# A change to a kernel

A Trainium2 kernel in raw Bass. Each change is traced through the code before it is run; then its result is given, and at the end why.

## The inputs

From the reference program:

~~~python
kernel_name = 'mk_adj_preln_d2_adj_r2_819f32'
~~~

The reference program's inputs, by name, type and shape:

~~~text
x: float32 [3327, 256]
adj: float32 [3327, 3327]
L0_gnn_W1: float32 [256, 64]
L0_gnn_W2: float32 [64, 64]
L0_gnn_W3: float32 [256, 64]
L0_gnn_U1: float32 [2, 256, 256]
L0_gnn_U2: float32 [2, 256, 256]
L0_gnn_U3: float32 [2, 256, 256]
L0_gnn_gamma: float32 [256]
L0_gnn_beta: float32 [256]
L1_gnn_weight: float32 [256, 256]
L1_gnn_bias: float32 [256]
L1_gnn_node_w: float32 [256, 1]
L1_gnn_edge_w: float32 [256, 256]
~~~

## The kernel

This version passes the check below. Parts that the changes do not touch are left out, as marked.

~~~python
from contextlib import ExitStack
import numpy as np
import concourse.bass as bass
from concourse import mybir
ALU = mybir.AluOpType
ACT = mybir.ActivationFunctionType
F32 = mybir.dt.float32
F16 = mybir.dt.float16
BF16 = mybir.dt.bfloat16
AX = mybir.AxisListType
P = 128
N = 3327
NT = -(-N // P)
NPAD = NT * P
D = 256
DA = 64
KC = D // P
HALF = NT // 2
CH = 512
NCH = -(-N // CH)
NPAIR = NT // 2
GRP = 4
# ... lines 23 to 34 stand in the diff
    def start(self, base):
        self.base, self.n = base, 0
    def link(self, ins):
        self.n += 1
        ins.then_inc(self.sem, 1)
        self.eng.wait_ge(self.sem, self.base + self.n)
def chunk_width(c):
    return min(CH, N - c * CH)
def group_blocks(q):
    return range(GRP * q, min(GRP * q + GRP, NT))
def program(nc, x, adjT, adjR, W1T, W2, W3, U1, U2, U3, gamma, beta, weight, bias, node_w, edge_w, ident_in, out):
    with ExitStack() as ctx:
        def scratch(name, shape):
            return nc.dram_tensor(name, shape, F32, kind="Internal").ap()
        h_d = scratch("h_d", (NT, P, D))
        sx_d = [scratch(f"sx{s}_d", (NT, P, D * (s + 1))) for s in range(2)]
        xa_d = [scratch(f"xa{s}_d", (NT, P, D)) for s in range(2)]
# ... lines 52 to 65 stand in the diff
        csum = sb("csum", [P, NT], F32)
        def spread(stat):
            return stat.unsqueeze(2).to_broadcast([P, NT, D])
        def normalize(own, act_in, act_out, v, sq, mean, var, root, inv, tmp):
            own.link(nc.vector.tensor_reduce(mean[:], v[:], AX.X, ALU.add))
            own.link(nc.vector.tensor_scalar(mean[:], mean[:], 1.0 / D, None, ALU.mult))
            nc.vector.tensor_tensor(v[:], v[:], spread(mean[:]), ALU.subtract).then_inc(act_in, 1)
            own.eng.wait_ge(act_in, 1)
            own.eng.wait_ge(act_out, 1)
# ... lines 75 to 89 left out
        with ExitStack() as l0:
            sb0 = sb_in(l0)
            qs = sb0("qs", [P, NPAD], F16)
            kh2 = sb0("kh2", [P, NPAD], F16)
            kl2 = sb0("kl2", [P, NPAD], F16)
            wq2 = sb0("wq2", [P, KC, P], F32)
# ... lines 96 to 116 stand in the diff
            hth = sb1("hth", [P, KC, NPAD], F16)
            htl = sb1("htl", [P, KC, NPAD], F16)
            sup = sb1("sup", [P, NT, 2 * D], F16)
            natt = sb1("natt", [P, NT], F32)
            phase_mid(nc, sem, psum, sb_in, locals())
# ... lines 122 to 133 stand in the diff
        w2 = sb("w2", [DA, DA], F32)
        sq = sb("sq", [P, NT, D], F32)
        mean, var, root, inv, tmp = (sb(n, [P, NT], F32) for n in ("mean0", "var0", "root0", "inv0", "tmp0"))
        loaded, consts, own_dve = sem("h_loaded"), sem("h_consts"), sem("h_own_dve")
        var_ready, root_ready = sem("h_var_ready"), sem("h_root_ready")
        h_ready, h_stored = sem("h_ready"), sem("h_stored")
        w12_done, w12_ready = sem("h_w12_done"), sem("h_w12_ready")
        xt_done, xt_ready = sem("h_xt_done"), sem("h_xt_ready")
        qk_done, q_high, k_high, qk_taken = sem("h_qk_done"), sem("h_q_high"), sem("h_k_high"), sem("h_qk_taken")
        block = c.enter_context(nc.Block())
        @block.sync
        def _(sp):
            sp.dma_start(xs[:], x).then_inc(loaded, 16)
            sp.dma_start(ident[:], ident_in).then_inc(loaded, 16)
# ... lines 148 to 150 left out
                sp.dma_start(wk2[:, :, half * DA:(half + 1) * DA],
                             W3.rearrange("(c p) n -> p c n", p=P)).then_inc(loaded, 16)
# ... lines 153 to 184 stand in the diff
                    dve.wait_ge(q_high, t + 1)
                    own.link(nc.vector.tensor_tensor(qs[DA:P, cols], psum[3][DA:P, 0:P], q16[DA:P, 0, :], ALU.subtract))
                    nc.vector.tensor_copy(qs[0:DA, cols], q16[0:DA, 0, :]).then_inc(qk_taken, 1)
        @block.scalar
        def _(act):
            act.wait_ge(w12_done, 1)
            for half in range(2):
                nc.scalar.activation(wq2[:, :, half * DA:(half + 1) * DA],
                                     psum[0][:, 0:KC * DA].rearrange("p (c n) -> p c n", c=KC), ACT.Copy).then_inc(w12_ready, 1)
            env["square_and_root"](act, var_ready, root_ready, xs, sq, var, root)
            act.sem_inc(qk_taken, 1)
# ... lines 196 to 202 stand in the diff
                    act.wait_ge(qk_taken, 1 + t)
                    nc.scalar.activation(q16[:, 0, :], psum[3][:, 0:P], ACT.Copy).then_inc(q_high, 1)
        @block.tensor
        def _(pe):
            pe.wait_ge(loaded, 96)
            for k in range(KC):
                last = nc.tensor.matmul(psum[0][:, k * DA:(k + 1) * DA], w1t[:, k * P:(k + 1) * P], w2[:], start=True, stop=True)
# ... lines 210 to 222 stand in the diff
                    for w, bank in ((wk2, 2), (wq2, 3)):
# ... lines 224 to 456 stand in the diff
        sb = sb_in(c)
# ... lines 458 to 464 stand in the diff
        loaded, own_dve, own_sp = sem("b_loaded"), sem("b_own_dve"), sem("b_scales")
        t_in = [sem("b_tin0"), sem("b_tin1")]
        xt_done, xt_ready = sem("b_xt_done"), sem("b_xt_ready")
        qk_done, q_high, k_high, uz_done, z_ready, z_stored = (sem("b_" + n) for n in (
# ... lines 469 to 471 left out
        def _(sp):
# ... lines 473 to 475 left out
            with sp.Fori(0, NPAIR) as m:
                for u in range(2):
                    t = 2 * m + u
                    sp.wait_ge(z_ready, 1 + 2 * m)
                    for n, dram in enumerate((sx_d[0], xa_d[0], h_d)):
                        sp.dma_start(tin[:, u, n, :], dram[bass.ds(t, 1)].rearrange("a p d -> p (a d)")).then_inc(t_in[u], 16)
        @block.vector
        def _(dve):
            own = Own(dve, own_dve)
            own.link(nc.vector.tensor_scalar(csum[:], csum[:], 1.0, None, ALU.add))
            own.link(nc.vector.tensor_scalar(csum[:], csum[:], 1e-12, None, ALU.max))
# ... lines 487 to 493 stand in the diff
                    own.start(5 + PER * t)
# ... lines 495 to 507 stand in the diff
                    nc.vector.tensor_tensor(qs[DA:P, cols], psum[3][DA:P, 0:P], q16[DA:P, :], ALU.subtract)
                    nc.vector.tensor_copy(qs[0:DA, cols], q16[0:DA, :])
# ... lines 510 to 514 left out
                    nc.vector.scalar_tensor_tensor(out=z[:, u], in0=psum[4][:, D:2 * D], scalar=cinv[:, t1], in1=z[:, u],
                                                   op0=ALU.mult, op1=ALU.add).then_inc(z_ready, 1)
# ... lines 517 to 532 left out
        def _(pe):
# ... lines 534 to 537 left out
            with pe.Fori(0, NPAIR) as m:
                for u in range(2):
# ... lines 540 to 542 left out
                    for n in range(2):
                        for k in range(KC):
                            b = n * KC + k
                            last = nc.tensor.transpose(psum[1][:, b * P:(b + 1) * P], tin[:, u, n, k * P:(k + 1) * P], ident[:])
# ... lines 547 to 549 left out
                    for w, bank in ((wk2, 2), (wq2, 3)):
                        for k in range(KC):
                            last = nc.tensor.matmul(psum[bank][:, 0:P], w[:, k, :], xT[:, u, KC + k, :], start=(k == 0), stop=(k == KC - 1))
# ... lines 553 to 555 left out
                    for k in range(KC):
                        last = nc.tensor.matmul(psum[5][:, 0:D], xT[:, u, KC + k, :], u3[:, k, :], start=(k == 0), stop=(k == KC - 1))
                    last.then_inc(uz_done, 1)
def flat(ap):
    return ap.rearrange("p a d -> p (a d)")
def phase_mid(nc, sem, psum, sb_in, env):
    U1, U2, U3 = env["U1"], env["U2"], env["U3"]
    ident, z_d, x1_d = env["ident"], env["z_d"], env["x1_d"]
    sx_d, xa_d, rinv, cinv = (env[n] for n in ("sx_d", "xa_d", "rinv", "cinv"))
    hth, htl, sup, natt = (env[n] for n in ("hth", "htl", "sup", "natt"))
    with ExitStack() as c:
        sb = sb_in(c)
# ... lines 568 to 577 left out
        tin = sb("m_tin", [P, 2, 4, D], F32)
# ... lines 579 to 584 left out
        loaded, own_dve = sem("m_loaded"), sem("m_own_dve")
        t_in = [sem("m_tin0"), sem("m_tin1")]
        xt_done, xt_ready, uz_done, y_ready = (sem("m_" + n) for n in ("xt_done", "xt_ready", "uz_done", "y_ready"))
# ... lines 588 to 731 left out
    ident, adjR, x1_d, out = env["ident"], env["adjR"], env["x1_d"], env["out"]
    hth, htl, sup, natt = (env[n] for n in ("hth", "htl", "sup", "natt"))
    psL, psT, psA = psum[0:2], psum[2:4], psum[4:6]
    with ExitStack() as c:
        sb = sb_in(c)
# ... lines 737 to 740 left out
        wh = sb("e_wh", [P, 2, CH], F16)
        wl = sb("e_wl", [P, 2, CH], F16)
        xr = sb("e_xr", [P, 2, D], F32)
        bias = sb("e_bias", [P, D], F32)
        o = sb("e_out", [P, 2, D], F32)
        mx = sb("e_mx", [P, 2, NCH], F32)
        nb, den, fac = (sb("e_" + n, [P, 2], F32) for n in ("nb", "den", "fac"))
        S = {n: sem("e_" + n) for n in (
            "bias_in", "adj_in0", "adj_in1", "xr_in0", "xr_in1", "lg_done", "lg_free", "nb_ready", "exp_done", "w_ready",
            "tr_done", "hi_done", "lo_done", "ax_done", "out_ready", "out_stored0", "out_stored1", "own_dve", "zero", "pen_ready")}
# ... lines 751 to 789 left out
                    nc.gpsimd.tensor_tensor(em[:, u], em[:, u], adj[:, u], ALU.mult).then_inc(S["w_ready"], 1)
        @block.scalar
        def _(act):
            def exps(t, par):
                act.wait_ge(S["nb_ready"], t + 1)
                act.wait_ge(S["out_ready"], t + 1)
                nc.scalar.activation(em[:, par, 0:N], em[:, par, 0:N], ACT.Exp, bias=nb[:, par:par + 1],
                                     accum_out=den[:, par:par + 1]).then_inc(S["exp_done"], 1)
            def body(t, m, par, last):
                if not last:
                    exps(t + 1, 1 - par)
                for q in range(NGRP):
                    g = NGRP * t + q
                    b = (NGRP * par + q) % 2
                    w = P * len(group_blocks(q))
                    act.wait_ge(S["tr_done"], g + 1)
                    act.wait_ge(S["ax_done"], g + 1)
                    nc.scalar.activation(wh[:, b, 0:w], psT[b][:, 0:w], ACT.Copy).then_inc(S["hi_done"], 1)
# ... lines 808 to 820 left out
            def take(t, par):
                for ch in range(NCH):
                    b = (NCH * par + ch) % 2
                    w = chunk_width(ch)
                    dve.wait_ge(S["lg_done"], NCH * t + ch + 1)
                    nc.vector.tensor_scalar(em[:, par, ch * CH:ch * CH + w], psL[b][:, 0:w], 1.0, None, ALU.mult, ALU.max,
                                            accum_out=mx[:, par, ch:ch + 1]).then_inc(S["lg_free"], 1)
                dve.wait_ge(S["lg_free"], 2 + NCH * (t + 1))
                nc.vector.tensor_reduce(nb[:, par:par + 1], mx[:, par], AX.X, ALU.max, negate=True).then_inc(S["nb_ready"], 1)
            def body(t, m, par, last):
                own.start(1 + PER * t)
                if not last:
                    take(t + 1, 1 - par)
                for q in range(NGRP):
                    b = (NGRP * par + q) % 2
                    w = P * len(group_blocks(q))
                    dve.wait_ge(S["hi_done"], NGRP * t + q + 1)
                    nc.vector.tensor_tensor(wl[:, b, 0:w], psT[b][:, 0:w], wh[:, b, 0:w], ALU.subtract).then_inc(S["lo_done"], 1)
                if not isinstance(t, int):
                    penalty(t + 2, par, m + 1)
                own.link(nc.vector.reciprocal(fac[:, par:par + 1], den[:, par:par + 1]))
                own.link(nc.vector.tensor_tensor(fac[:, par:par + 1], fac[:, par:par + 1], natt[:, bass.ds(t, 1)], ALU.mult))
                dve.wait_ge(S[f"xr_in{par}"], 16 * m + 16)
                own.link(nc.vector.tensor_tensor(xr[:, par], xr[:, par], bias[:], ALU.add))
                dve.wait_ge(S[f"out_stored{par}"], 16 + 16 * m)
                dve.wait_ge(S["ax_done"], 2 + NGRP * (t + 1))
                nc.vector.scalar_tensor_tensor(out=o[:, par], in0=psA[par][:, 0:D], scalar=fac[:, par:par + 1], in1=xr[:, par],
                                               op0=ALU.mult, op1=ALU.add).then_inc(S["out_ready"], 1)
# ... lines 849 to 932 left out
~~~

## The check

Each version is built for the chip and then run in the instruction-level simulator with its race detector on. The run must end, and the outputs must be finite and agree with the reference within bounds. A version can fail by a data race, a semaphore race, a deadlock, NaN or inf, wrong values, a read of memory that it has not written, or a refusal by the build. The simulator fills memory that was never written with NaN and refuses most reads of bytes that still belong to an earlier tile. The race detector takes semaphore waits and drains, with what follows from them, as order. Queue order serves between TensorE's matmuls and transposes, except in the row-tile case below; on another engine it does not order a compute instruction's write after an earlier compute instruction's read, whatever the distance. It also counts as data races, when nothing orders them, two engines on one PSUM bank and 32-partition quadrant, reads included; two matmuls from different row tiles of one tiling mode into one bank and quadrant; and two Pool instructions in which different Q7 cores both read or both write the same 16 partitions, the cores being counted from each operand's start partition. A wait on an engine's compute instruction covers its earlier compute instructions. Most reads of SBUF or PSUM bytes last written under another tensor's name are refused, padding included.

## Change 1, to the kernel above

~~~diff
--- before.py
+++ after.py
@@ -23,12 +23,15 @@
 NGRP = -(-NT // GRP)
 EPS = 1e-5
 P_NUC = 0.9
-LN_PSCALE = 10 * float(np.log(2.0))
 NEG_BIG = -9000000000000000.0
 BISECT = 19
 LOG_STEP = 8.0
 LEAST = 0.9 * (1 - P_NUC) / N
-HROW = 2 * D + 2
+HROW = D + 1
+TRIPLES = -(-NT // 3)
+BEATS = 2 * BISECT + 2
+PIECES = (0, 7, 14, 20, 26)
+NPIECE = len(PIECES) - 1
 class Own:
     def __init__(self, eng, sem):
         self.eng, self.sem, self.base, self.n = eng, sem, 0, 0
@@ -52,14 +55,12 @@
         z_d = scratch("z_d", (NT, P, D))
         x1_d = scratch("x1_d", (P, NT, D))
         psum = [ctx.enter_context(nc.psum_tensor(f"bank{b}", [P, CH], F32)) for b in range(8)]
-        psL, psT, psA, psS = psum[0:2], psum[2:4], psum[4:6], psum[6:8]
         def sb_in(stack):
             return lambda name, shape, dt: stack.enter_context(nc.sbuf_tensor(name, shape, dt))
         def sem(name):
             return ctx.enter_context(nc.semaphore(name))
         sb = sb_in(ctx)
         ident = sb("ident", [P, P], F32)
-        identh = sb("identh", [P, P], F16)
         rinv = sb("rinv", [P, NT], F32)
         cinv = sb("cinv", [P, NT], F32)
         rsum = sb("rsum", [P, NT], F32)
@@ -96,21 +97,16 @@
             wk2 = sb0("wk2", [P, KC, P], F32)
             with ExitStack() as s0:
                 sbs = sb_in(s0)
-                hb = sbs("hb", [P, NT, HROW], F16)
+                hb = sbs("hb", [P, NT, HROW], F32)
                 phase_h(nc, sem, psum, sb_in, locals())
-                layer_step(nc, sem, psL, psT, psA, psS, sb_in, 0, qs, kh2, kl2, adjT, identh, ident,
-                           lambda j: hb[:, j, 0:D], lambda j: hb[:, j, D + 2:HROW],
-                           lambda j: hb[:, j, 0:D + 1], lambda j: hb[:, j, D + 2:HROW],
+                layer_step(nc, sem, psum, sb_in, 0, qs, kh2, kl2, adjT, ident, hb, hb,
                            sx_d[0], xa_d[0], rsum, csum)
             with ExitStack() as s1:
                 sbs = sb_in(s1)
-                x2h = sbs("x2h", [P, NT, 2 * D], F16)
-                x2l = sbs("x2l", [P, NT, 2 * D], F16)
-                xab = sbs("xab", [P, NT, 2 * D], F16)
+                x2 = sbs("x2", [P, NT, 2 * D], F32)
+                xab = sbs("xab", [P, NT, D], F32)
                 phase_between(nc, sem, psum, sb_in, locals())
-                layer_step(nc, sem, psL, psT, psA, psS, sb_in, 1, qs, kh2, kl2, adjT, identh, ident,
-                           lambda j: xab[:, j, 0:D], lambda j: xab[:, j, D:2 * D],
-                           lambda j: x2h[:, j, :], lambda j: x2l[:, j, :],
+                layer_step(nc, sem, psum, sb_in, 1, qs, kh2, kl2, adjT, ident, x2, xab,
                            sx_d[1], xa_d[1], rsum, csum)
         with ExitStack() as l1:
             sb1 = sb_in(l1)
@@ -122,12 +118,11 @@
             phase_edges(nc, sem, psum, sb_in, locals())
 def phase_h(nc, sem, psum, sb_in, env):
     x, W1T, W2, W3, ident_in = env["x"], env["W1T"], env["W2"], env["W3"], env["ident_in"]
-    ident, identh, hb, h_d = env["ident"], env["identh"], env["hb"], env["h_d"]
+    ident, hb, h_d = env["ident"], env["hb"], env["h_d"]
     qs, kh2, kl2, wq2, wk2 = (env[n] for n in ("qs", "kh2", "kl2", "wq2", "wk2"))
     with ExitStack() as c:
         sb = sb_in(c)
         xs = sb("xs", [P, NT, D], F32)
-        hrow = sb("hrow", [P, 2, D], F32)
         xT = sb("xT", [P, 2, KC, P], F32)
         q16 = sb("q16", [P, 2, P], F16)
         w1t = sb("w1t", [DA, D], F32)
@@ -153,32 +148,22 @@
             with sp.Fori(0, NPAIR) as m:
                 for u in range(2):
                     sp.wait_ge(h_ready, 2 * m + u + 1)
-                    sp.dma_start(h_d[bass.ds(2 * m + u, 1)].rearrange("a p d -> p (a d)"), hrow[:, u, :]).then_inc(h_stored, 16)
-            sp.wait_ge(h_stored, 16 + 16 * NT)
+                    sp.dma_start(h_d[bass.ds(2 * m + u, 1)].rearrange("a p d -> p (a d)"), flat(hb[:, bass.ds(2 * m + u, 1), 0:D])).then_inc(h_stored, 16)
+            sp.wait_ge(h_stored, 16 * NT)
         @block.vector
         def _(dve):
             own = Own(dve, own_dve)
             dve.wait_ge(loaded, 96)
-            nc.vector.tensor_copy(identh[:], ident[:]).then_inc(consts, 1)
-            nc.vector.memset(hb[:, :, D:D + 2], 1.0).then_inc(consts, 1)
+            nc.vector.memset(hb[:, :, D:HROW], 1.0).then_inc(consts, 1)
             env["normalize"](own, var_ready, root_ready, xs, sq, mean, var, root, inv, tmp)
             base = own.n
-            PER = 3
-            dve.sem_inc(h_stored, 16)
-            dve.sem_inc(xt_done, 1)
+            PER = 1
             with dve.Fori(0, NPAIR) as m:
                 for u in range(2):
                     t = 2 * m + u
                     own.start(base + PER * t)
-                    row = hrow[:, u, :]
-                    dve.wait_ge(h_stored, 16 + 32 * m)
-                    dve.wait_ge(xt_done, 1 + 2 * m)
-                    ins = nc.vector.tensor_scalar(row, flat(xs[:, bass.ds(t, 1), :]), 0.0, None, ALU.max)
-                    ins.then_inc(h_ready, 1)
-                    dve.wait_ge(h_ready, t + 1)
-                    own.link(nc.vector.tensor_copy(hb[:, bass.ds(t, 1), 0:D].rearrange("p a d -> p (a d)"), row))
-                    own.link(nc.vector.tensor_tensor(hb[:, bass.ds(t, 1), D + 2:HROW].rearrange("p a d -> p (a d)"), row,
-                                                     hb[:, bass.ds(t, 1), 0:D].rearrange("p a d -> p (a d)"), ALU.subtract))
+                    nc.vector.tensor_scalar(flat(hb[:, bass.ds(t, 1), 0:D]), flat(xs[:, bass.ds(t, 1), :]), 0.0, None,
+                                            ALU.max).then_inc(h_ready, 1)
                     cols = bass.ds(t * P, P)
                     dve.wait_ge(k_high, t + 1)
                     nc.vector.tensor_tensor(kl2[:, cols], psum[2][:, 0:P], kh2[:, cols], ALU.subtract)
@@ -196,7 +181,7 @@
             with act.Fori(0, NPAIR) as m:
                 for u in range(2):
                     t = 2 * m + u
-                    act.wait_ge(xt_done, 1 + t + 1)
+                    act.wait_ge(xt_done, t + 1)
                     nc.scalar.activation(xT[:, u], psum[1][:, 0:D].rearrange("p (c n) -> p c n", c=KC), ACT.Copy).then_inc(xt_ready, 1)
                     act.wait_ge(qk_done, t + 1)
                     nc.scalar.activation(kh2[:, bass.ds(t * P, P)], psum[2][:, 0:P], ACT.Copy).then_inc(k_high, 1)
@@ -210,13 +195,13 @@
             last.then_inc(w12_done, 1)
             pe.wait_ge(w12_ready, 2)
             pe.sem_inc(xt_ready, 1)
-            with pe.Fori(0, NPAIR) as m:
+            for m in range(NPAIR):
                 for u in range(2):
                     t = 2 * m + u
                     pe.wait_ge(h_ready, t + 1)
                     pe.wait_ge(xt_ready, 1 + t)
                     for k in range(KC):
-                        last = nc.tensor.transpose(psum[1][:, k * P:(k + 1) * P], hrow[:, u, k * P:(k + 1) * P], ident[:])
+                        last = nc.tensor.transpose(psum[1][:, k * P:(k + 1) * P], hb[:, t, k * P:(k + 1) * P], ident[:])
                     last.then_inc(xt_done, 1)
                     pe.wait_ge(xt_ready, 1 + t + 1)
                     pe.wait_ge(qk_taken, 1 + t)
@@ -224,233 +209,309 @@
                         for k in range(KC):
                             last = nc.tensor.matmul(psum[bank][:, 0:P], w[:, k, :], xT[:, u, k, :], start=(k == 0), stop=(k == KC - 1))
                     last.then_inc(qk_done, 1)
-def layer_step(nc, sem, psL, psT, psA, psS, sb_in, s, qs, kh2, kl2, adjT, identh, ident,
-               a_high, a_low, s_high, s_low, sx_d, xa_d, rsum, csum):
+def due(b, start, stop, count):
+    def before(x):
+        return min(max(x - start, 0), stop - start) * count // (stop - start)
+    return range(before(b), before(b + 1))
+def roles(g):
+    return [r for r in (0, 1, 2) if 3 * g + r < NT]
+def load_order(g):
+    return [r for r in (2, 0, 1) if r in roles(g)]
+def home(g, r):
+    return 3 * (g % 2) + (r + g // 2) % 3
+def layer_step(nc, sem, psum, sb_in, s, qs, kh2, kl2, adjT, ident, s_op, a_op, sx_d, xa_d, rsum, csum):
     SW = D * (s + 1)
+    SN = SW + (1 - s)
     tag = f"s{s}_"
+    NSLAB = 2 if s else 4
+    psL, psT, psA, psS = psum[0:2], psum[2:4], psum[4:6], psum[6:8]
+    LOADS = [(g, r) for g in range(TRIPLES) for r in load_order(g)]
+    DONE = [(g, r) for g in range(TRIPLES) for r in roles(g)]
     with ExitStack() as c:
         sb = sb_in(c)
-        rows = sb(tag + "rows", [P, 4, NPAD], F32)
-        dump = sb(tag + "dump", [P, NPAD], BF16)
-        slab = sb(tag + "slab", [P, 2, HALF, P], F32)
-        sh = sb(tag + "sh", [P, 2, HALF, P], F16)
-        sl = sb(tag + "sl", [P, 2, HALF, P], F16)
-        wh = sb(tag + "wh", [P, 2, CH], F16)
-        wl = sb(tag + "wl", [P, 2, CH], F16)
-        sx_out = sb(tag + "sx_out", [P, 2, SW], F32)
+        rows = sb(tag + "rows", [P, 6, NPAD], F32)
+        dump = sb(tag + "dump", [P, N], BF16)
+        adump = sb(tag + "adump", [P, N], BF16)
+        slab = sb(tag + "slab", [P, NSLAB, 7, P], F32)
+        wT = sb(tag + "wT", [P, 2, CH], F32)
+        sx_out = sb(tag + "sx_out", [P, SW], F32)
         xa_out = sb(tag + "xa_out", [P, 2, D], F32)
-        mx = sb(tag + "mx", [P, 2, 2, NCH], F32)
-        nb = sb(tag + "nb", [P, 2, 2], F32)
-        Z = sb(tag + "Z", [P, 2, 2], F32)
-        target, low, mid, mass, above, kept, rk = (
-            sb(tag + n, [P, 2], F32) for n in ("target", "low", "mid", "mass", "above", "kept", "rk"))
+        mx = sb(tag + "mx", [P, 6, NCH], F32)
+        nb, Z, target, low, mid, hit, mass, kept, rk = (
+            sb(tag + n, [P, 6], F32) for n in ("nb", "Z", "target", "low", "mid", "hit", "mass", "kept", "rk"))
+        cnt, gap, tot = (sb(tag + n, [P, 2], F32) for n in ("cnt", "gap", "tot"))
         if s == 0:
             colacc = sb("colacc", [P, NT, P], F32)
         S = {n: sem(tag + n) for n in (
-            "lg_done", "lg_free", "nb_ready", "exp_done", "w_ready", "rk_ready", "tr_done", "hi_done", "lo_done",
-            "ax_done", "acc_free", "xa_stored", "slab_in0", "slab_in1", "sh_done", "sl_done", "half_used",
-            "sa_free", "sx_stored", "own_dve", "own_pool", "rows_zero")}
-        def pairs(eng, body):
-            with eng.Fori(0, (NPAIR - 1) // 2) as m:
-                body(2 * m, 0, False)
-                body(2 * m + 1, 1, False)
-            body(NPAIR - 1, 0, True)
+            "lg_done", "lg_free", "nb_ready", "exp_done", "w_ready", "rk_ready", "tr_done", "ev_done", "ax_done",
+            "acc_free", "xa_stored", "slab_used", "sa_free", "sx_stored", "col_done", "rows_zero", "tot_ready", "a_eval", "csum_done")}
+        slab_in = [sem(f"{tag}slab_in{i}") for i in range(NSLAB)]
+        mass_done = [sem(f"{tag}mass{r}") for r in range(2)]
+        mid_ready, low_ready, hit_ready = ([sem(f"{tag}{n}{r}") for r in range(3)] for n in ("mid", "low", "hit"))
+        def st(t, g, r):
+            k = 3 * (g % 2) + r
+            return t[:, k:k + 1]
+        def row(g, r):
+            return rows[:, home(g, r), 0:N]
         block = c.enter_context(nc.Block())
         @block.sync
         def _(sp):
-            with sp.Fori(0, NT) as t:
-                for f in range(2):
-                    sp.wait_ge(S["sl_done"], 2 * t + f + 1)
+            for i in range(NPIECE * NT):
+                t, p = divmod(i, NPIECE)
+                n = PIECES[p + 1] - PIECES[p]
+                if i >= NSLAB:
+                    sp.wait_ge(S["slab_used"], i - NSLAB + 1)
                     if s == 0:
-                        sp.wait_ge(S["own_pool"], 2 * t + f + 1)
-                    sp.dma_start(slab[:, f], adjT[bass.ds(t, 1), :, f * HALF:(f + 1) * HALF, :].rearrange(
-                        "a p j i -> p (a j) i")).then_inc(S[f"slab_in{f}"], 16)
+                        sp.wait_ge(S["col_done"], i - NSLAB + 2)
+                sp.dma_start(slab[:, i % NSLAB, 0:n, :], adjT[t, :, PIECES[p]:PIECES[p + 1], :]).then_inc(slab_in[i % NSLAB], 16)
         @block.gpsimd
         def _(pool):
-            own = Own(pool, S["own_pool"])
+            def begin(g, r):
+                pool.wait_ge(S["exp_done"], LOADS.index((g, r)) + 1)
+                sign = -1.0 if r == 2 else 1.0
+                nc.gpsimd.tensor_scalar(st(target, g, r), st(Z, g, r), P_NUC, None, ALU.mult).then_inc(low_ready[r], 1)
+                nc.gpsimd.tensor_scalar(st(low, g, r), st(Z, g, r), sign * LEAST, None, ALU.mult).then_inc(low_ready[r], 1)
+                nc.gpsimd.tensor_scalar(st(mid, g, r), st(Z, g, r), sign * LEAST * 2.0 ** LOG_STEP, None, ALU.mult).then_inc(mid_ready[r], 1)
+            def decide(g, it, r):
+                n = BISECT * g + it
+                keep = ALU.max
+                have = st(mass, g, r)
+                if r == 2:
+                    keep = ALU.min
+                    have = tot[:, 1:2]
+                    pool.wait_ge(S["a_eval"], 2 * (n + 1))
+                    pool.wait_ge(mid_ready[2], BISECT * g + it + 1)
+                    nc.gpsimd.tensor_scalar(tot[:, 0:1], cnt[:, it % 2:it % 2 + 1], float(N), st(mid, g, r), ALU.add, ALU.mult).then_inc(S["tot_ready"], 1)
+                    pool.wait_ge(S["tot_ready"], 2 * n + 1)
+                    nc.gpsimd.tensor_scalar(have, tot[:, 0:1], -0.5, gap[:, it % 2:it % 2 + 1], ALU.mult, ALU.add).then_inc(S["tot_ready"], 1)
+                    pool.wait_ge(S["tot_ready"], 2 * n + 2)
+                else:
+                    pool.wait_ge(mass_done[r], n + 1)
+                pool.wait_ge(low_ready[r], (BISECT + 2) * g + it + 2)
+                pool.wait_ge(mid_ready[r], BISECT * g + it + 1)
+                nc.gpsimd.tensor_scalar(st(hit, g, r), have, st(target, g, r), st(mid, g, r), ALU.is_ge, ALU.mult).then_inc(hit_ready[r], 1)
+                pool.wait_ge(hit_ready[r], n + 1)
+                if it + 1 < BISECT:
+                    nc.gpsimd.tensor_scalar(st(mid, g, r), st(hit, g, r), st(low, g, r), 2.0 ** (LOG_STEP / 2 ** (it + 1)),
+                                            keep, ALU.mult).then_inc(mid_ready[r], 1)
+                if r == 2 and it + 1 == BISECT:
+                    nc.gpsimd.tensor_scalar(st(low, g, r), st(hit, g, r), st(low, g, r), -1.0, keep, ALU.mult).then_inc(low_ready[r], 1)
+                else:
+                    nc.gpsimd.tensor_scalar(st(low, g, r), st(hit, g, r), st(low, g, r), None, keep).then_inc(low_ready[r], 1)
+            def column_sums(i):
+                p = i % NPIECE
+                part = colacc[:, PIECES[p]:PIECES[p + 1], :]
+                pool.wait_ge(slab_in[i % NSLAB], 16 * (i // NSLAB + 1))
+                pool.wait_ge(S["col_done"], max(i - NPIECE, 0) + 1 + (i >= NPIECE))
+                nc.gpsimd.tensor_tensor(part, part, slab[:, i % NSLAB, 0:PIECES[p + 1] - PIECES[p], :], ALU.add).then_inc(S["col_done"], 1)
             if s == 0:
-                nc.gpsimd.memset(colacc[:], 0.0).then_inc(S["own_pool"], 2)
-            with pool.Fori(0, NT) as t:
-                for f in range(2):
-                    h = 2 * t + f
-                    pool.wait_ge(S["sh_done"], h + 1)
-                    pool.wait_ge(S["half_used"], h + 1)
-                    if s == 0:
-                        pool.wait_ge(S["own_pool"], 2 + h)
-                        nc.gpsimd.tensor_tensor(colacc[:, f * HALF:(f + 1) * HALF, :], colacc[:, f * HALF:(f + 1) * HALF, :],
-                                                slab[:, f], ALU.add).then_inc(S["own_pool"], 1)
-                    nc.gpsimd.tensor_tensor(sl[:, f], slab[:, f], sh[:, f], ALU.subtract).then_inc(S["sl_done"], 1)
+                nc.gpsimd.memset(colacc[:], 0.0).then_inc(S["col_done"], 1)
+            for r in load_order(0):
+                begin(0, r)
+            for g in range(TRIPLES):
+                for it in range(BISECT):
+                    for r in roles(g):
+                        decide(g, it, r)
+                        if s == 0 and r < 2:
+                            for i in due(2 * it + r, 4, 2 * BISECT, NPIECE * len(roles(g))):
+                                column_sums(3 * NPIECE * g + i)
+                for r in load_order(g + 1):
+                    begin(g + 1, r)
         @block.scalar
         def _(act):
+            def exponent(l):
+                g, r = LOADS[l]
+                act.wait_ge(S["nb_ready"], l + 1)
+                nc.scalar.activation(row(g, r), row(g, r), ACT.Exp, bias=st(nb, g, r),
+                                     accum_out=st(Z, g, r)).then_inc(S["exp_done"], 1)
+            def evacuate(n):
+                w = P * len(group_blocks(n % NGRP))
+                act.wait_ge(S["tr_done"], n + 1)
+                if n >= 2:
+                    act.wait_ge(S["ax_done"], n - 1)
+                nc.scalar.activation(wT[:, n % 2, 0:w], psT[n % 2][:, 0:w], ACT.Copy).then_inc(S["ev_done"], 1)
+            def attended(f):
+                act.wait_ge(S["ax_done"], NGRP * (f + 1))
+                act.wait_ge(S["rk_ready"], f + 1)
+                if f >= 2:
+                    act.wait_ge(S["xa_stored"], 16 * (f - 1))
+                nc.scalar.activation(xa_out[:, f % 2], psA[f % 2][:, 0:D], ACT.Copy, scale=rk[:, f % 6:f % 6 + 1]).then_inc(S["acc_free"], 1)
+                act.wait_ge(S["acc_free"], f + 1)
+                g, r = DONE[f]
+                act.dma_start(xa_d[3 * g + r], xa_out[:, f % 2]).then_inc(S["xa_stored"], 16)
+            def swept(t):
+                act.wait_ge(S["slab_used"], NPIECE * (t + 1))
+                if t >= 1:
+                    act.wait_ge(S["sx_stored"], 16 * t)
+                if s == 0:
+                    nc.scalar.activation(rsum[:, t:t + 1], psS[t % 2][:, D:D + 1], ACT.Copy)
+                nc.scalar.activation(sx_out[:], psS[t % 2][:, 0:SW], ACT.Copy).then_inc(S["sa_free"], 1)
+                act.wait_ge(S["sa_free"], t + 1)
+                act.dma_start(sx_d[t], sx_out[:]).then_inc(S["sx_stored"], 16)
+            def fill(g, b):
+                if g >= 1:
+                    quads = NGRP * len(roles(g - 1))
+                    for n in due(b, 1, 1 + quads, quads):
+                        evacuate(3 * NGRP * (g - 1) + n)
+                    for n in due(b, 3, 3 + quads, quads):
+                        if n % NGRP == NGRP - 1:
+                            attended(3 * (g - 1) + n // NGRP)
+                    if b == 2:
+                        swept(3 * (g - 1) + len(roles(g - 1)) - 1)
+                for k in due(b, 12, 32, 2):
+                    if g < TRIPLES and k < len(roles(g)) - 1:
+                        swept(3 * g + k)
+                if g + 1 < TRIPLES and b in (20, 29, 37):
+                    k = (20, 29, 37).index(b)
+                    if k < len(roles(g + 1)):
+                        exponent(3 * (g + 1) + k)
             act.wait_ge(S["rows_zero"], 1)
-            def exps(kk, par):
-                act.wait_ge(S["nb_ready"], kk + 1)
-                for u in range(2):
-                    r = rows[:, 2 * par + u, 0:N]
-                    nc.scalar.activation(r, r, ACT.Exp, bias=nb[:, par, u:u + 1],
-                                         accum_out=Z[:, par, u:u + 1]).then_inc(S["exp_done"], 1)
-            def body(k, par, last):
-                if not last:
-                    exps(k + 1, 1 - par)
-                for u in range(2):
-                    for f in range(2):
-                        h = 4 * k + 2 * u + f
-                        act.wait_ge(S[f"slab_in{f}"], 16 * (2 * k + u + 1))
-                        act.wait_ge(S["half_used"], h + 1)
-                        nc.scalar.activation(sh[:, f], slab[:, f], ACT.Copy).then_inc(S["sh_done"], 1)
-                    t = 2 * k + u
-                    act.wait_ge(S["half_used"], 2 + 2 * (t + 1))
-                    act.wait_ge(S["sx_stored"], 16 + 16 * t)
-                    if s == 0:
-                        nc.scalar.activation(rsum[:, bass.ds(t, 1)], psS[u][:, D:D + 1], ACT.Copy)
-                    nc.scalar.activation(sx_out[:, u], psS[u][:, 0:SW], ACT.Copy).then_inc(S["sa_free"], 1)
-                    act.wait_ge(S["sa_free"], 2 + t + 1)
-                    act.dma_start(sx_d[bass.ds(t, 1)].rearrange("a p d -> p (a d)"), sx_out[:, u]).then_inc(S["sx_stored"], 16)
-                for u in range(2):
-                    for q in range(NGRP):
-                        g = NGRP * u + q
-                        w = P * len(group_blocks(q))
-                        act.wait_ge(S["tr_done"], 2 * NGRP * k + g + 1)
-                        act.wait_ge(S["ax_done"], 2 * NGRP * k + g + 1)
-                        nc.scalar.activation(wh[:, g % 2, 0:w], psT[g % 2][:, 0:w], ACT.Copy).then_inc(S["hi_done"], 1)
-                    t = 2 * k + u
-                    act.wait_ge(S["ax_done"], 2 + NGRP * (t + 1))
-                    act.wait_ge(S["rk_ready"], k + 1)
-                    act.wait_ge(S["xa_stored"], 16 + 16 * t)
-                    nc.scalar.activation(xa_out[:, u], psA[u][:, 0:D], ACT.Copy, scale=rk[:, u:u + 1]).then_inc(S["acc_free"], 1)
-                    act.wait_ge(S["acc_free"], 2 + t + 1)
-                    act.dma_start(xa_d[bass.ds(t, 1)].rearrange("a p d -> p (a d)"), xa_out[:, u]).then_inc(S["xa_stored"], 16)
-            act.sem_inc(S["sx_stored"], 16)
-            act.sem_inc(S["xa_stored"], 16)
-            exps(0, 0)
-            pairs(act, body)
-            act.wait_ge(S["sx_stored"], 16 + 16 * NT)
-            act.wait_ge(S["xa_stored"], 16 + 16 * NT)
+            for l in range(3):
+                exponent(l)
+            for g in range(TRIPLES):
+                for it in range(BISECT):
+                    c1 = slice(it % 2, it % 2 + 1)
+                    n = BISECT * g + it
+                    if 2 in roles(g):
+                        act.wait_ge(mid_ready[2], n + 1)
+                        nc.scalar.activation(adump[:], row(g, 2), ACT.Sign, bias=st(mid, g, 2), accum_out=cnt[:, c1]).then_inc(S["a_eval"], 1)
+                    fill(g, 2 * it)
+                    if 2 in roles(g):
+                        act.wait_ge(S["a_eval"], 2 * n + 1)
+                        nc.scalar.activation(adump[:], row(g, 2), ACT.Relu, bias=st(mid, g, 2), accum_out=gap[:, c1]).then_inc(S["a_eval"], 1)
+                    fill(g, 2 * it + 1)
+            for b in range(BEATS):
+                fill(TRIPLES, b)
+            act.wait_ge(S["sx_stored"], 16 * NT)
+            act.wait_ge(S["xa_stored"], 16 * NT)
         @block.vector
         def _(dve):
-            own = Own(dve, S["own_dve"])
+            def take(n):
+                l, ch = divmod(n, NCH)
+                g, r = LOADS[l]
+                w = chunk_width(ch)
+                if ch == 0 and g >= 2:
+                    old = next(q for q in roles(g - 2) if home(g - 2, q) == home(g, r))
+                    dve.wait_ge(S["tr_done"], NGRP * (3 * (g - 2) + old + 1))
+                dve.wait_ge(S["lg_done"], n + 1)
+                nc.vector.tensor_scalar(rows[:, home(g, r), ch * CH:ch * CH + w], psL[n % 2][:, 0:w], 1.0, None, ALU.mult, ALU.max,
+                                        accum_out=mx[:, home(g, r), ch:ch + 1]).then_inc(S["lg_free"], 1)
+            def highest(l):
+                g, r = LOADS[l]
+                dve.wait_ge(S["lg_free"], NCH * (l + 1))
+                nc.vector.tensor_reduce(st(nb, g, r), mx[:, home(g, r)], AX.X, ALU.max, negate=True).then_inc(S["nb_ready"], 1)
+            def evaluate(g, it, r):
+                n = BISECT * g + it
+                dve.wait_ge(mid_ready[r], n + 1)
+                if n + r >= 1:
+                    dve.wait_ge(mass_done[1 - r], n + r)
+                nc.vector.scalar_tensor_tensor(out=dump[:], in0=row(g, r), scalar=st(mid, g, r), in1=row(g, r),
+                                               op0=ALU.is_gt, op1=ALU.mult, accum_out=st(mass, g, r)).then_inc(mass_done[r], 1)
+            def cut(g, r):
+                f = 3 * g + r
+                dve.wait_ge(low_ready[r], (BISECT + 2) * (g + 1))
+                nc.vector.scalar_tensor_tensor(out=row(g, r), in0=row(g, r), scalar=st(low, g, r), in1=row(g, r),
+                                               op0=ALU.is_gt if r < 2 else ALU.is_ge, op1=ALU.mult,
+                                               accum_out=kept[:, f % 6:f % 6 + 1]).then_inc(S["w_ready"], 1)
+            def scale(f):
+                dve.wait_ge(S["w_ready"], f + 1)
+                if f >= 6:
+                    dve.wait_ge(S["acc_free"], f - 5)
+                nc.vector.reciprocal(rk[:, f % 6:f % 6 + 1], kept[:, f % 6:f % 6 + 1]).then_inc(S["rk_ready"], 1)
             nc.vector.memset(rows[:, :, N:NPAD], 0.0).then_inc(S["rows_zero"], 1)
-            def take_logits(kk, par):
-                for u in range(2):
-                    for ch in range(NCH):
-                        g = NCH * u + ch
-                        w = chunk_width(ch)
-                        dve.wait_ge(S["lg_done"], 2 * NCH * kk + g + 1)
-                        nc.vector.tensor_scalar(rows[:, 2 * par + u, ch * CH:ch * CH + w], psL[g % 2][:, 0:w], 1.0, None,
-                                                ALU.mult, ALU.max, accum_out=mx[:, par, u, ch:ch + 1]).then_inc(S["lg_free"], 1)
-                dve.wait_ge(S["lg_free"], 2 + 2 * NCH * (kk + 1))
-                own.link(nc.vector.tensor_reduce(nb[:, par], mx[:, par], AX.X, ALU.max, negate=True))
-                nc.vector.tensor_scalar(nb[:, par], nb[:, par], LN_PSCALE, None, ALU.add).then_inc(S["nb_ready"], 1)
-            def body(k, par, last):
-                own.start(FIRST + PER * k)
-                if not last:
-                    take_logits(k + 1, 1 - par)
-                dve.wait_ge(S["exp_done"], 2 * (k + 1))
-                own.link(nc.vector.tensor_scalar(target[:], Z[:, par], P_NUC, None, ALU.mult))
-                own.link(nc.vector.tensor_scalar(low[:], Z[:, par], LEAST, None, ALU.mult))
+            for n in range(3 * NCH):
+                take(n)
+                if n % NCH == NCH - 1:
+                    highest(n // NCH)
+            for g in range(TRIPLES):
                 for it in range(BISECT):
-                    own.link(nc.vector.tensor_scalar(mid[:], low[:], 2.0 ** (LOG_STEP / 2 ** it), None, ALU.mult))
-                    for u in range(2):
-                        r = rows[:, 2 * par + u, 0:N]
-                        own.link(nc.vector.scalar_tensor_tensor(out=dump[:, 0:N], in0=r, scalar=mid[:, u:u + 1], in1=r,
-                                                                op0=ALU.is_gt, op1=ALU.mult, accum_out=mass[:, u:u + 1]))
-                    own.link(nc.vector.tensor_tensor(above[:], mass[:], target[:], ALU.is_ge))
-                    own.link(nc.vector.tensor_tensor(above[:], above[:], mid[:], ALU.mult))
-                    own.link(nc.vector.tensor_tensor(low[:], low[:], above[:], ALU.max))
-                for u in range(2):
-                    r = rows[:, 2 * par + u, 0:N]
-                    nc.vector.scalar_tensor_tensor(out=r, in0=r, scalar=low[:, u:u + 1], in1=r,
-                                                   op0=ALU.is_gt, op1=ALU.mult, accum_out=kept[:, u:u + 1]).then_inc(S["w_ready"], 1)
-                dve.wait_ge(S["w_ready"], 2 * (k + 1))
-                dve.wait_ge(S["acc_free"], 2 + 2 * k)
-                nc.vector.reciprocal(rk[:], kept[:]).then_inc(S["rk_ready"], 1)
-                for g in range(2 * NGRP):
-                    w = P * len(group_blocks(g % NGRP))
-                    dve.wait_ge(S["hi_done"], 2 * NGRP * k + g + 1)
-                    nc.vector.tensor_tensor(wl[:, g % 2, 0:w], psT[g % 2][:, 0:w], wh[:, g % 2, 0:w],
-                                            ALU.subtract).then_inc(S["lo_done"], 1)
-                if not last:
-                    assert own.n == PER, own.n
-            FIRST, PER = 1, 1 + 2 + 6 * BISECT
-            own.start(0)
-            take_logits(0, 0)
-            pairs(dve, body)
+                    for r in range(2):
+                        b = 2 * it + r
+                        evaluate(g, it, r)
+                        if g >= 1 and b == 2:
+                            cut(g - 1, 2)
+                        if g >= 1 and b == 3:
+                            for q in roles(g - 1):
+                                scale(3 * (g - 1) + q)
+                        if g + 1 < TRIPLES:
+                            loads = len(roles(g + 1))
+                            for n in due(b - 1, 8, 35, NCH * loads):
+                                if n % NCH == NCH - 1:
+                                    highest(3 * (g + 1) + n // NCH)
+                            for n in due(b, 8, 35, NCH * loads):
+                                take(3 * NCH * (g + 1) + n)
+                for r in range(2):
+                    cut(g, r)
+            for q in roles(TRIPLES - 1):
+                scale(3 * (TRIPLES - 1) + q)
             if s == 0:
-                dve.wait_ge(S["own_pool"], 1 + 2 * NT)
-                own.start(FIRST + PER * (NPAIR - 1) + own.n)
-                own.link(nc.vector.tensor_reduce(csum[:], colacc[:], AX.X, ALU.add))
+                dve.wait_ge(S["col_done"], 1 + NPIECE * NT)
+                nc.vector.tensor_reduce(csum[:], colacc[:], AX.X, ALU.add).then_inc(S["csum_done"], 1)
+                dve.wait_ge(S["csum_done"], 1)
         @block.tensor
         def _(pe):
+            def logits(n):
+                l, ch = divmod(n, NCH)
+                g, r = LOADS[l]
+                t = 3 * g + r
+                w = chunk_width(ch)
+                if n >= 2:
+                    pe.wait_ge(S["lg_free"], n - 1)
+                cols = slice(ch * CH, ch * CH + w)
+                lhs = qs[:, t * P:(t + 1) * P]
+                nc.tensor.matmul(psL[n % 2][:, 0:w], lhs, kh2[:, cols], start=True, stop=False)
+                nc.tensor.matmul(psL[n % 2][:, 0:w], lhs, kl2[:, cols], start=False, stop=True).then_inc(S["lg_done"], 1)
+            def sweep(i):
+                t, p = divmod(i, NPIECE)
+                acc = psS[t % 2][:, 0:SN]
+                if p == 0:
+                    if t >= 2:
+                        pe.wait_ge(S["sa_free"], t - 1)
+                    nc.tensor.matmul(acc, ident[:], s_op[:, t, 0:SN], start=True, stop=False)
+                pe.wait_ge(slab_in[i % NSLAB], 16 * (i // NSLAB + 1))
+                for j in range(PIECES[p], PIECES[p + 1]):
+                    ins = nc.tensor.matmul(acc, slab[:, i % NSLAB, j - PIECES[p], :], s_op[:, j, 0:SN], start=False, stop=(j == NT - 1))
+                ins.then_inc(S["slab_used"], 1)
+            def transposes(n):
+                f, q = divmod(n, NGRP)
+                g, r = DONE[f]
+                if q == 0:
+                    pe.wait_ge(S["w_ready"], f + 1)
+                if n >= 2:
+                    pe.wait_ge(S["ev_done"], n - 1)
+                for k, j in enumerate(group_blocks(q)):
+                    ins = nc.tensor.transpose(psT[n % 2][:, k * P:(k + 1) * P], rows[:, home(g, r), j * P:(j + 1) * P], ident[:])
+                ins.then_inc(S["tr_done"], 1)
+            def attend(n):
+                f, q = divmod(n, NGRP)
+                if q == 0 and f >= 2:
+                    pe.wait_ge(S["acc_free"], f - 1)
+                pe.wait_ge(S["ev_done"], n + 1)
+                for k, j in enumerate(group_blocks(q)):
+                    ins = nc.tensor.matmul(psA[f % 2][:, 0:D], wT[:, n % 2, k * P:(k + 1) * P], a_op[:, j, 0:D],
+                                           start=(j == 0), stop=(j == NT - 1))
+                ins.then_inc(S["ax_done"], 1)
             pe.wait_ge(S["rows_zero"], 1)
-            def logits(kk):
-                for u in range(2):
-                    t = 2 * kk + u
-                    for ch in range(NCH):
-                        g = NCH * u + ch
-                        w = chunk_width(ch)
-                        pe.wait_ge(S["lg_free"], 2 * NCH * kk + g + 1)
-                        cols = slice(ch * CH, ch * CH + w)
-                        lhs = qs[:, t * P:(t + 1) * P] if isinstance(t, int) else qs[:, bass.ds(t * P, P)]
-                        nc.tensor.matmul(psL[g % 2][:, 0:w], lhs, kh2[:, cols], start=True, stop=False)
-                        nc.tensor.matmul(psL[g % 2][:, 0:w], lhs, kl2[:, cols], start=False, stop=True).then_inc(S["lg_done"], 1)
-            def sweep(k):
-                for u in range(2):
-                    t = 2 * k + u
-                    acc = psS[u]
-                    pe.wait_ge(S["sa_free"], t + 1)
-                    tt = bass.ds(t, 1)
-                    def own_row(part):
-                        ap = part(tt)
-                        return ap.rearrange("p a d -> p (a d)")
-                    nh = SW + (1 - s)
-                    nc.tensor.matmul(acc[:, 0:nh], identh[:], own_row(s_high), start=True, stop=False)
-                    nc.tensor.matmul(acc[:, 0:SW], identh[:], own_row(s_low), start=False, stop=False, skip_group_check=True)
-                    for f in range(2):
-                        h = 4 * k + 2 * u + f
-                        pe.wait_ge(S["sh_done"], h + 1)
-                        pe.wait_ge(S["sl_done"], 2 + h + 1)
-                        for jj in range(HALF):
-                            j = f * HALF + jj
-                            nc.tensor.matmul(acc[:, 0:nh], sh[:, f, jj, :], s_high(j), start=False, stop=False)
-                            nc.tensor.matmul(acc[:, 0:SW], sh[:, f, jj, :], s_low(j), start=False, stop=False, skip_group_check=True)
-                            ins = nc.tensor.matmul(acc[:, 0:nh], sl[:, f, jj, :], s_high(j), start=False, stop=(j == NT - 1))
-                        ins.then_inc(S["half_used"], 1)
-            def transposes(k, par, g):
-                u, q = divmod(g, NGRP)
-                pe.wait_ge(S["lo_done"], 2 * NGRP * k + g + 1)
-                for n, j in enumerate(group_blocks(q)):
-                    ins = nc.tensor.transpose(psT[g % 2][:, n * P:(n + 1) * P], rows[:, 2 * par + u, j * P:(j + 1) * P], ident[:])
-                ins.then_inc(S["tr_done"], 1)
-            def attend(k, g):
-                u, q = divmod(g, NGRP)
-                acc = psA[u][:, 0:D]
-                if q == 0:
-                    pe.wait_ge(S["acc_free"], 2 * k + u + 1)
-                pe.wait_ge(S["lo_done"], 2 + 2 * NGRP * k + g + 1)
-                for n, j in enumerate(group_blocks(q)):
-                    blk = slice(n * P, (n + 1) * P)
-                    nc.tensor.matmul(acc, wh[:, g % 2, blk], a_high(j), start=(j == 0), stop=False)
-                    nc.tensor.matmul(acc, wh[:, g % 2, blk], a_low(j), start=False, stop=False)
-                    ins = nc.tensor.matmul(acc, wl[:, g % 2, blk], a_high(j), start=False, stop=(j == NT - 1))
-                ins.then_inc(S["ax_done"], 1)
-            def body(k, par, last):
-                if not last:
-                    logits(k + 1)
-                sweep(k)
-                for g in range(2 * NGRP + 1):
-                    if g < 2 * NGRP:
-                        if g % NGRP == 0:
-                            pe.wait_ge(S["w_ready"], 2 * k + g // NGRP + 1)
-                        transposes(k, par, g)
+            for n in range(3 * NCH):
+                logits(n)
+            for g in range(TRIPLES + 1):
+                for b in range(BEATS):
                     if g >= 1:
-                        attend(k, g - 1)
-            for n in ("lg_free", "ax_done", "lo_done", "acc_free", "half_used", "sa_free", "sl_done"):
-                pe.sem_inc(S[n], 2)
-            logits(0)
-            pairs(pe, body)
+                        first = 3 * NGRP * (g - 1)
+                        quads = NGRP * len(roles(g - 1))
+                        for n in due(b, 0, quads, quads):
+                            transposes(first + n)
+                        for n in due(b, 1, 1 + quads, quads):
+                            attend(first + n)
+                    if g + 1 < TRIPLES:
+                        for n in due(b, 7, 34, NCH * len(roles(g + 1))):
+                            logits(3 * NCH * (g + 1) + n)
+                    if g < TRIPLES:
+                        for i in due(b, 3, BEATS - 1, NPIECE * len(roles(g))):
+                            sweep(3 * NPIECE * g + i)
 def phase_between(nc, sem, psum, sb_in, env):
     U1, U2, U3 = env["U1"], env["U2"], env["U3"]
-    ident, x2h, x2l, xab, h_d, z_d = (env[n] for n in ("ident", "x2h", "x2l", "xab", "h_d", "z_d"))
+    ident, x2, xab, h_d, z_d = (env[n] for n in ("ident", "x2", "xab", "h_d", "z_d"))
     sx_d, xa_d, rinv, cinv, rsum, csum = (env[n] for n in ("sx_d", "xa_d", "rinv", "cinv", "rsum", "csum"))
     qs, kh2, kl2, wq2, wk2 = (env[n] for n in ("qs", "kh2", "kl2", "wq2", "wk2"))
     with ExitStack() as c:
@@ -458,7 +519,6 @@
         u12 = sb("b_u12", [P, KC, 2 * D], F32)
         u3 = sb("b_u3", [P, KC, D], F32)
         tin = sb("b_tin", [P, 2, 3, D], F32)
-        x2 = sb("b_x2", [P, 2, D], F32)
         xT = sb("b_xT", [P, 2, 2 * KC, P], F32)
         q16 = sb("b_q16", [P, P], F16)
         z = sb("b_z", [P, 2, D], F32)
@@ -487,7 +547,7 @@
             own.link(nc.vector.reciprocal(cinv[:], csum[:]))
             own.link(nc.vector.tensor_scalar(rsum[:], rsum[:], 1e-12, None, ALU.max))
             own.link(nc.vector.reciprocal(rinv[:], rsum[:]))
-            PER = 8
+            PER = 5
             with dve.Fori(0, NPAIR) as m:
                 for u in range(2):
                     t = 2 * m + u
@@ -495,13 +555,9 @@
                     t1 = bass.ds(t, 1)
                     cols = bass.ds(t * P, P)
                     dve.wait_ge(t_in[u], 48 * (m + 1))
-                    own.link(nc.vector.tensor_scalar(x2[:, 0], tin[:, u, 0], rinv[:, t1], None, ALU.mult))
-                    own.link(nc.vector.tensor_scalar(x2[:, 1], tin[:, u, 0], cinv[:, t1], None, ALU.mult))
-                    x2f = x2[:].rearrange("p a d -> p (a d)")
-                    own.link(nc.vector.tensor_copy(flat(x2h[:, t1, :]), x2f))
-                    own.link(nc.vector.tensor_tensor(flat(x2l[:, t1, :]), x2f, flat(x2h[:, t1, :]), ALU.subtract))
-                    own.link(nc.vector.tensor_copy(flat(xab[:, t1, 0:D]), tin[:, u, 1]))
-                    own.link(nc.vector.tensor_tensor(flat(xab[:, t1, D:2 * D]), tin[:, u, 1], flat(xab[:, t1, 0:D]), ALU.subtract))
+                    own.link(nc.vector.tensor_scalar(flat(x2[:, t1, 0:D]), tin[:, u, 0], rinv[:, t1], None, ALU.mult))
+                    own.link(nc.vector.tensor_scalar(flat(x2[:, t1, D:2 * D]), tin[:, u, 0], cinv[:, t1], None, ALU.mult))
+                    own.link(nc.vector.tensor_copy(flat(xab[:, t1, :]), tin[:, u, 1]))
                     dve.wait_ge(k_high, t + 1)
                     nc.vector.tensor_tensor(kl2[:, cols], psum[2][:, 0:P], kh2[:, cols], ALU.subtract)
                     dve.wait_ge(q_high, t + 1)
~~~

### Trace

**Step 1. Hunks in order.**
- Constants: `LN_PSCALE` goes, `HROW = D + 1` = 257. New: `TRIPLES` = 9, `BEATS` = 40, `PIECES` (7, 7, 6, 6 blocks).
- Program: `identh` and the `psL..psS` names go; `hb`, `x2`, `xab` become F32; both `layer_step` calls change.
- phase_h: `hrow` goes. DVE writes `hb` directly; `h_d` stores and transposes read `hb`. `PER` is 1, and the `h_stored`/`xt_done` pre-increments go.
- layer_step is rewritten: six `rows` homes, `slab` slots, `wT`, `adump`, stats of six columns. The bisection decisions move to Pool and role 2 evaluation to ACT. Many semaphores are new.
- phase_between: `x2` is resident F32, `PER` is 5.

**Step 2. Constants.** N = 3327, so NT = 26, NPAD = 3328, NCH = 7 (last width 255) and NGRP = 7. Triple 8 holds tiles 24 and 25, so `roles(8)` = [0, 1].

**Step 3. Does step 1 of the layers still fit?** For s = 1, in bytes:
- ident 512, four NT stats 416, qs/kh2/kl2 19968, wq2/wk2 2048: 22944.
- x2 53248 and xab 26624: 102816.
- rows 6·13312 = 79872: 182688. dump and adump 13308: 195996.
- slab 7168, wT 4096, sx_out 2048, xa_out 2048: 211356.
- mx 168, nine stats 216, cnt/gap/tot 24: 211764.

The limit is about 208 KiB, or about 212,800. Rounding the small tensors up to 32 bytes adds under 300, so it fits by about 800 bytes. Step s = 0 is near 178 KB.

**Step 4. phase_h counts.** Per tile DVE has one link, the `qs` subtract, so `PER = 1` agrees. ACT now waits `xt_done` for `t + 1`, and the matching pre-increment is gone. The store waits `h_ready` 2m+u+1, and `hb` rows are never rewritten. The final `sp.wait_ge(h_stored, 16 * NT)` matches 26 stores. `memset(hb[:, :, D:HROW], 1.0)` writes the ones column, disjoint from the rows. No printed line waits on `consts`. This hunk holds.

**Step 5. phase_between.** The links per tile are x2 twice, xab once, and two more in the part left out if 8 was right before. Three of six front links were removed: 8 − 3 = 5. Consistent.

**Step 6. Slab ring, s = 0, NSLAB = 4.** Piece 4 waits `slab_used >= 1` and `col_done >= 2`, that is the memset and piece 0. PE waits `slab_in[0] >= 32` for piece 4. Each slot semaphore has one DMA in flight. Piece 103 waits `col_done >= 101`, where memset plus pieces 0..99 is 101. Closed by `S["col_done"], i - NSLAB + 2`.

**Step 7. PSUM.** Banks: psL 0-1, psT 2-3, psA 4-5, psS 6-7. `logits(n)` waits `lg_free` n−1; `transposes(n)` waits `ev_done` n−1; psS waits `sa_free` t−1; psA waits `acc_free` f−1. In each, reuse two trips later follows the reader. psS for s = 1 is 512 fp32, one bank exactly, with one start per group, so the zero region costs no other group its bits.

**Step 8. Row homes.** `take` for triple g ≥ 2 waits `tr_done` for the g−2 tile with the same home. The pad column is zeroed once and never overwritten. `w_ready` order is cut(g,0), cut(g,1), then cut(g,2) at beat 2 of g+1, which matches DONE. `kept` slot f%6 is rewritten long after `scale(f-6)`, with `mass_done` waits between.

**Step 9. Role 2 algebra.** `mid` is −τ. cnt is #above − #below and gap is Σmax(x−τ, 0). tot1 = −0.5·(cnt+N)·mid + gap is the mass above τ. `keep = ALU.min` on negatives mirrors max, and the last trip multiplies by −1. Values agree apart from ties.

**Step 10. DVE and ACT scratch.** `dump` write after write is closed by `dve.wait_ge(mass_done[1 - r], n + r)`. `adump` is closed by `a_eval` 2n+1 and then by `mid_ready[2]`. `cnt` slot 0 is used at it = 18 and again at it = 0 of the next triple; begin(g+1, 2) is issued on Pool after all of g's decisions, and ACT's wait on it covers them.

**Step 11. Pool bookkeeping.** Per triple and role, `low_ready` gains 2 + 19 = 21 = `BISECT + 2`, and `mid_ready` gains 1 + 18 = 19. At g = 0, it = 0, r = 0 the waits are `mass_done[0]` 1, `low_ready[0]` 2, `mid_ready[0]` 1, all reachable. Reading `hit` after writing it is closed by `hit_ready` n+1.

**Step 12. Is rewriting `low` ordered after its last read?** The reads and writes after that wait are:
- `st(mid, g, r), st(hit, g, r), st(low, g, r), 2.0 ** (...)`: reads `low` as a scalar, increments `mid_ready[r]`.
- `st(low, g, r), st(hit, g, r), st(low, g, r), None, keep`: writes the same `low` column, increments `low_ready[r]`.

Between them stands no wait. `pool.wait_ge(hit_ready[r], n + 1)` precedes both, and the next `mid_ready` wait comes in the following decide, after the write. Both run on Pool. The check says queue order off TensorE does not order a write after an earlier read. The Trainium skill's GPSIMD Engine Reference likewise says consecutive Pool instructions are no barrier between the cores, although here each core touches only its own partitions. Under the stated rule this pair is an unordered read and write of SBUF. It happens at the first decision, g = 0, it = 0, r = 0, and on every trip but the last. The replaced DVE code put `own.link` on the `mid` read before the `low` write.

**Step 13. xa_out stores.** `attended(f)` waits `xa_stored >= 16 * (f - 1)`, with stores 0..f−1 already issued. At f = 2 the value 16 is asked while stores 0 and 1 may both be in flight. Increments of store 1 can help meet a wait meant for store 0. The Trainium skill's DMA page warns of exactly this: two DMAs in flight sharing one semaphore. ACT then rewrites `xa_out[:, 0]`. `sx_stored` by contrast waits for every issued store. This is a second fault, of the semaphore kind, met only once triple 1 is under way.

**Step 14. Deadlock.** PE's last trip g = 9 runs transposes and attends for triple 8, and ACT's last `fill(TRIPLES, b)` loop serves them. `swept` of tile 25 falls at b == 2 of that loop. No cycle shows.

**Step 15. Weighing.** Space, counts, values and PSUM hold up. Two orderings do not: Pool's rewrite of `low` right after the `mid` update reads it, and the shared `xa_stored`. The first is met in the opening bisection trip and depends on no timing, so a data race is the forecast, with a semaphore race on `xa_stored` next.

Verdict before the run: it fails with a data race (chance of passing: 24 in 100).

### Result

The version failed with a semaphore race.

~~~text
SemaphoreRace: Activation (I-5696) waits for semaphore $125 s0_xa_stored >= 16, which can be met by Activation (I-5615) (incremented it to 16) and also by Activation (I-5655) (incremented it to 32): on hardware the wait may pass after either.
~~~

## Trying a fix

Step 13 found this fault: `act.wait_ge(S["xa_stored"], 16 * (f - 1))` asks 16 at f = 2, with stores I-5615 and I-5655 both out on `s0_xa_stored`. Asking for 16 * f leaves no uncounted store. Step 12's unordered read and write of `low` gets a wait too.

~~~diff
--- before.py
+++ after.py
@@ -295,4 +295,5 @@
                     nc.gpsimd.tensor_scalar(st(mid, g, r), st(hit, g, r), st(low, g, r), 2.0 ** (LOG_STEP / 2 ** (it + 1)),
                                             keep, ALU.mult).then_inc(mid_ready[r], 1)
+                    pool.wait_ge(mid_ready[r], BISECT * g + it + 2)
                 if r == 2 and it + 1 == BISECT:
                     nc.gpsimd.tensor_scalar(st(low, g, r), st(hit, g, r), st(low, g, r), -1.0, keep, ALU.mult).then_inc(low_ready[r], 1)
@@ -334,6 +335,6 @@
                 act.wait_ge(S["ax_done"], NGRP * (f + 1))
                 act.wait_ge(S["rk_ready"], f + 1)
-                if f >= 2:
-                    act.wait_ge(S["xa_stored"], 16 * (f - 1))
+                if f >= 1:
+                    act.wait_ge(S["xa_stored"], 16 * f)
                 nc.scalar.activation(xa_out[:, f % 2], psA[f % 2][:, 0:D], ACT.Copy, scale=rk[:, f % 6:f % 6 + 1]).then_inc(S["acc_free"], 1)
                 act.wait_ge(S["acc_free"], f + 1)
~~~

At tile f exactly f stores have been issued, so 16 * f needs all of them and the next increment is ordered after the wait. This is the form `sx_stored` already has, and the final total of 16 * NT stays. On Pool, `mid_ready[r]` reaches BISECT * g + it + 2 with the update just issued, so `low` is rewritten after its read and nothing can block. No space or semaphore is added. The remaining risk is an unseen fault further on. Chance of passing: 77 in 100.

The patched version deadlocked.

~~~text
DeadlockException: Deadlock detected!
simulate(): machine quiescent with 42 timeline(s) still parked — deadlock:
  core 0 I-11583: parked on DeviceAcquire { device: Engine { engine: PE, component: WAIT_STAGE }, role: OTHER, parts: DeviceParts { mask: 65535, mode: 0 } }
  core 0 I-11583: parked on SemWait { wait: SyncWait { sync_type: semaphore, id: 122, ant_name: Some("s0_ev_done"), wait_mode: sem_ge_imm, wait_value: Some(138), wait_reg: None }, receive_overhead_ns: 29 }
  core 0 I-11584: parked on DeviceAcquire { device: Engine { engine: PE, component: WAIT_STAGE }, role: OTHER, parts: DeviceParts { mask: 65535, mode: 0 } }
  core 0 I-11585: parked on DeviceAcquire { device: Engine { engine: PE, component: WAIT_STAGE }, role: OTHER, parts: DeviceParts { mask: 65535, mode: 0 } }
[cut]
~~~

### A second try, on top of the first

The first fault is gone; a deadlock it hid shows, independent of that patch. The printed list is cut. PE waits `ev_done` 138, attend(137): g = 7, block 11, evacuated in ACT's `fill(7, 12)`. DVE stands in beat 9: the take for triple 8 starts with role 0, home 1, and waits `tr_done` 140 of tile (6, 1), which PE transposes only by beat 13. Without DVE, Pool cannot decide trip 5, so ACT's Sign of trip 6 never gets `mid`, and beat 12 is not reached. A full triple starts with role 2 and needs only old role 0. The same two-load schedule also ends `highest` at beat 35 against `exponent` at 29. The repair must give triple 8 the last two load slots on PE, DVE and ACT; changing `load_order` would leave the second cycle.

~~~diff
--- before.py
+++ after.py
@@ -364,6 +364,6 @@
                         swept(3 * g + k)
                 if g + 1 < TRIPLES and b in (20, 29, 37):
-                    k = (20, 29, 37).index(b)
-                    if k < len(roles(g + 1)):
+                    k = (20, 29, 37).index(b) + len(roles(g + 1)) - 3
+                    if k >= 0:
                         exponent(3 * (g + 1) + k)
             act.wait_ge(S["rows_zero"], 1)
@@ -437,8 +437,8 @@
                         if g + 1 < TRIPLES:
                             loads = len(roles(g + 1))
-                            for n in due(b - 1, 8, 35, NCH * loads):
+                            for n in due(b - 1, 35 - 9 * loads, 35, NCH * loads):
                                 if n % NCH == NCH - 1:
                                     highest(3 * (g + 1) + n // NCH)
-                            for n in due(b, 8, 35, NCH * loads):
+                            for n in due(b, 35 - 9 * loads, 35, NCH * loads):
                                 take(3 * NCH * (g + 1) + n)
                 for r in range(2):
@@ -506,5 +506,5 @@
                             attend(first + n)
                     if g + 1 < TRIPLES:
-                        for n in due(b, 7, 34, NCH * len(roles(g + 1))):
+                        for n in due(b, 34 - 9 * len(roles(g + 1)), 34, NCH * len(roles(g + 1))):
                             logits(3 * NCH * (g + 1) + n)
                     if g < TRIPLES:
~~~

Full triples keep 8 to 35 and 7 to 34. For triple 8 the takes run from 17 to 35: the first falls in beat 18, after PE's beat 13, and the second load starts in beat 27, after beat 20. `highest` comes in beats 26 and 35, ahead of the exponents in 29 and 37. All counts stay, and PE keeps its lead of one beat. What remains is step 1 of the layers and later phases, which the runs had not reached. Chance of passing: 78 in 100.

The patched version passed the check.

The run bears out both moves together, though no patch was run on a chip. The last patch cures the deadlock and gives up triple 8's early start of logits and takes. "The repair must give triple 8 the last two load slots" is too strong: other placements could clear both waits. The kept wait for `16 * f` orders more than needed, costing the overlap of two `xa_out` stores. The added `mid_ready` wait was never tested alone.

## Why change 1 failed

The check's rule on semaphores decides the first message: among DMA increments, one that a wait does not count must be ordered after the wait, or after the increments that the wait counts. At f = 2 the increment of store 1 is ordered after neither. The old kernel also had one semaphore for both halves of `xa_out`, but `act.wait_ge(S["xa_stored"], 16 + 16 * t)`, with its initial 16, covered every store already issued.

A chip could be harmed too. The Trainium skill's DMA page says early engine completions of a later DMA can fill the count; the Copy could then overwrite `xa_out[:, 0]` before store 0 has read all of it. That harm was not run.

The second fault is one of schedule. A wait placed inside the bisection may ask only for what the other engines can reach without the evaluations behind it. The old kernel kept to this by placement: `take_logits(k + 1, 1 - par)` and `exps(k + 1, 1 - par)` stood ahead of the bisection and of the work that follows it, so neither waited for a transpose or an evaluation of pair k.

The trace in hindsight. Step 13 found the first fault, with the right f and value; step 15 ranked it second. The ranking in step 15 is what misled: by the check's queue-order rule step 12 had called `low` written after `mid` reads it an unordered pair, and step 15 put that first. The first run reached f = 2, in triple 1, well after that pair first runs at g = 0, and its message names only the semaphore. The GPSIMD page has core k start an instruction only after finishing its own share of the one before, and both lines use the same partitions, so each core keeps read before write. Step 12 noted the shared partitions but went by the check's rule, which does not take queue order there. The patched version has a wait between the two lines, but the first run had none there, and the detector did not report the pair.

Step 14's "No cycle shows" was unchecked, and the second run disproved it for g = 7. Following only the last trip, g = 9, missed triple 8, whose two loads were spread over the beats meant for three. The second cycle, at ACT's beat 29, lies behind the one that the run met, and no run showed it by itself; the passing schedule removes both.

To carry over. When a change lets two DMA stores be in flight on one semaphore, check that each wait counts every store issued so far, save one whose increment is ordered after those that the wait counts, or give each buffer slot its own semaphore. Before ranking a same-engine Pool hazard above it for harm on a chip, check whether both accesses fall to the same Q7 core; the check's rule does not take queue order there even then. Where several engines share a schedule of beats, recount it for the short last group: each wait must be reachable without work that stands behind it.
